# A change to a kernel

A Trainium2 kernel in raw Bass. Each change is traced through the code before it is run; then its result is given, and at the end why.

## The inputs

From the reference program:

~~~python
kernel_name = 'mk_prb_d1_jaxref_r4_bb15a5'
~~~

The reference program's inputs, by name, type and shape:

~~~text
L0_attn_x: float32 [2, 2048, 256]
L0_attn_w_down_q: float32 [128, 256]
L0_attn_w_down_kv: float32 [128, 256]
L0_attn_w_up_q: float32 [1024, 128]
L0_attn_w_up_k: float32 [1024, 128]
L0_attn_w_up_v: float32 [1024, 128]
L0_attn_w_out: float32 [256, 1024]
L0_attn_ln_scale: float32 [256]
L0_attn_ln_bias: float32 [256]
L0_ffn_router_w: float32 [256, 16]
L0_ffn_w_gate_up: float32 [16, 256, 512]
L0_ffn_w_down: float32 [16, 256, 256]
~~~

## The kernel

This version passes the check below. Parts that the changes do not touch are left out, as marked.

~~~python
from contextlib import ExitStack
import concourse.bass as bass
import numpy as np
from concourse import mybir
ALU = mybir.AluOpType
ACT = mybir.ActivationFunctionType
AX = mybir.AxisListType
F32 = mybir.dt.float32
F32R = mybir.dt.float32r
U32 = mybir.dt.uint32
P = 128
B, S, D = 2, 2048, 256
H, DH = 16, 64
E, F = 16, 256
LATENT = 128
TOKENS = B * S
TILES = TOKENS // P
CH = 512
CT = CH // P
KD = D // P
KT = S // P
QC = S // CH
EPS = 1e-5
SCALE = 1.0 / 8.0
PAIRS = B * H // 2
CHOICES = 2
SLOT_TILES = 80
assert SLOT_TILES >= CHOICES * TOKENS // P + E - 1
def need(eng, semaphore, value):
    if isinstance(value, int) and value <= 0:
        return
    eng.wait_ge(semaphore, value)
def within(n, total):
    return not isinstance(n, int) or 0 <= n < total
class Memory:
    def __init__(self, nc, ctx):
        self.nc, self.ctx = nc, ctx
    def sb(self, name, shape, dtype=F32):
        return self.ctx.enter_context(self.nc.sbuf_tensor(name, shape, dtype))
    def bank(self, name):
        return self.ctx.enter_context(self.nc.psum_tensor(name, [P, CH], F32))
    def sem(self, name):
        return self.ctx.enter_context(self.nc.semaphore(name))
def phase_norm(nc, x, wdq, wdkv, wuv, router, ln_scale, ln_bias, identity, iota, earlier, iota_tiles,
               v_scratch, xn_scratch, acc_scratch, slot_rows, cT, slots, weights, tile_expert):
    chunks = TOKENS // CH
    with ExitStack() as ctx:
# ... lines 48 to 66 left out
        EMPTY = SLOT_TILES // chunks
# ... lines 68 to 104 left out
        turned = m.sem("turned")
# ... lines 106 to 126 left out
        PICKS = 6
        VN = 2 * CT
        def rolled(eng, step):
            for n in range(4):
                step(n // 2, n % 2)
            with eng.Fori(2, chunks // 2) as i:
                for u in range(2):
                    step(i, u)
            step(chunks // 2, 0)
        def previous(i, u):
            return (i, 0) if u == 1 else (i - 1, 1)
        @block.sync
        def _(sp):
            def load(i, u):
                sp.dma_start(x_in[u][:, :, :], x_t[2 * i + u]).then_inc(x_loaded[u], 16)
            load(0, 0)
            load(0, 1)
            sp.dma_start(ident[:, :], identity).then_inc(weights_in, 16)
            sp.dma_start(scale_sb[:, :], ln_scale).then_inc(weights_in, 16)
            sp.dma_start(bias_sb[:, :], ln_bias).then_inc(weights_in, 16)
            sp.dma_start(wdq_sb[:, :, :], wdq.rearrange("(k p) c -> p k c", p=P)).then_inc(weights_in, 16)
            sp.dma_start(wdkv_sb[:, :, :], wdkv.rearrange("(k p) c -> p k c", p=P)).then_inc(weights_in, 16)
            sp.dma_start(wuv_sb[:, :], wuv).then_inc(weights_in, 16)
            sp.dma_start(router_sb[:, :, :], router.rearrange("(k p) e -> p k e", p=P)).then_inc(weights_in, 16)
            sp.dma_start(iota_sb[:, :], iota).then_inc(weights_in, 16)
            sp.dma_start(earlier_sb[:, :], earlier).then_inc(weights_in, 16)
            sp.dma_start(iota_tiles_sb[:, :], iota_tiles).then_inc(weights_in, 16)
            def norms(i, u, more):
                n = 2 * i + u
                sp.wait_ge(norm1, CT * (n + 1))
                sp.sem_inc(passed, 1)
                sp.dma_start(xn_scratch[n].rearrange("(j p) d -> p j d", p=P), xn[u][:, :, :]).then_inc(kept_x[u], 16)
                sp.wait_ge(acc_set, n + 1)
                sp.sem_inc(passed, 1)
                sp.dma_start(acc_scratch[:, bass.ds(CT * n, CT), :], res_c[u][:, :, :]).then_inc(kept_r[u], 16)
                if more:
                    load(i + 1, u)
            def products(i, u):
                n = 2 * i + u
                sp.wait_ge(latent_out, 2 * (n + 1))
                sp.sem_inc(passed, 1)
                sp.dma_start(cT[:, :, bass.ds(CH * n, CH)], c_c[u][:, :, :]).then_inc(kept_v[u], 16)
                sp.wait_ge(v_out, VN * (n + 1))
                sp.sem_inc(passed, 1)
                sp.dma_start(v_scratch[n], v_c[u][:, :, :, :]).then_inc(kept_v[u], 16)
            norms(0, 0, True)
            norms(0, 1, True)
            products(0, 0)
            with sp.Fori(1, chunks // 2 - 1) as i:
                for u in range(2):
                    norms(i, u, True)
                    products(*previous(i, u))
            for u in range(2):
                norms(chunks // 2 - 1, u, False)
                products(*previous(chunks // 2 - 1, u))
            products(chunks // 2 - 1, 1)
            for u in range(2):
                sp.wait_ge(kept_x[u], 16 * (chunks // 2))
                sp.wait_ge(kept_r[u], 16 * (chunks // 2))
                sp.wait_ge(kept_v[u], 32 * (chunks // 2))
        @block.vector
        def _(dve):
            STEPS = 2 * (2 * CT + 1)
            def pick(n):
                def wait(semaphore, value):
                    dve.wait_ge(semaphore, value)
                    dve.sem_inc(passed, 1)
# ... lines 194 to 232 left out
            def step(i, u):
                n = 2 * i + u
                if within(n, chunks):
                    dve.wait_ge(x_loaded[u], 16 * (i + 1))
                    need(dve, turned, 4 * (n - 1))
                    need(dve, acc_set, n - 1)
                    need(dve, kept_x[u], 16 * i)
                    norm(i, u, 0, x_in[u], xn[u], norm1)
                    dve.wait_ge(norm1, CT * (n + 1))
                    norm(i, u, 1, xn[u], xn2[u], norm2)
                    if isinstance(n, int) and n == 0:
                        dve.wait_ge(weights_in, 16 * 10)
                    need(dve, latent, 2 * (n - 1))
                    for k in range(KD):
                        dve.wait_ge(turned, 4 * n + 3 + k)
                        nc.vector.tensor_scalar(hT_c[u][:, k, :], t_bank[2 + k][:, :], scale_sb[:, k:k + 1],
                                                bias_sb[:, k:k + 1], ALU.mult, ALU.add).then_inc(evac_h, 1)
                if within(n - 1, chunks):
                    dve.wait_ge(routed, n)
                    if not within(n, chunks):
                        pick(n - 1)
                    nc.vector.tensor_copy(logits[:, :, :],
                                          c_bank[0][:, 0:CT * E].rearrange("p (j e) -> p j e", e=E)).then_inc(routed_out, 1)
                    if not within(n, chunks):
                        pick(n)
            rolled(dve, step)
            step = [0]
            def link(ins):
                step[0] += 1
                ins.then_inc(route, 1)
                dve.wait_ge(route, step[0])
# ... lines 264 to 303 left out
        def _(act):
            def step(i, u):
                n = 2 * i + u
                if within(n - 1, chunks):
                    i1, v = previous(i, u)
                    need(act, kept_v[v], 32 * i1)
                    need(act, v_done, VN * (n - 2))
                    for k in range(2):
                        act.wait_ge(latent, 2 * (n - 1) + 1 + k)
                        nc.scalar.activation(c_c[v][:, k, :], c_bank[k][:, :], ACT.Copy).then_inc(latent_out, 1)
                if within(n, chunks):
                    need(act, routed, n - 1)
                    for k in range(KD):
                        act.wait_ge(turned, 4 * n + 1 + k)
                        nc.scalar.activation(xnT_c[u][:, k, :], t_bank[k][:, :], ACT.Copy).then_inc(evac_x, 1)
                    act.dma_start(slot_rows.rearrange("(m p t) d -> m p (t d)", p=P, t=EMPTY)[n], zeros[:, :]).then_inc(cleared, 16)
                if within(n - 1, chunks):
                    for j in range(CT):
                        for half in range(2):
                            act.wait_ge(v_done, VN * (n - 1) + 2 * j + half + 1)
                            nc.scalar.activation(v_c[v][:, H // 2 * half:H // 2 * (half + 1), j, :],
                                                 v_bank[half][:, :].rearrange("p (h d) -> p h d", d=DH), ACT.Copy).then_inc(v_out, 1)
            act.wait_ge(zeros_set, 1)
            rolled(act, step)
            act.wait_ge(gap_set, chunks)
            nc.scalar.activation(ratio[:, :], gap[:, :], ACT.Exp).then_inc(ratio_set, 1)
            act.wait_ge(cleared, 16 * chunks)
        @block.gpsimd
        def _(pool):
            def step(i, u):
                n = 2 * i + u
                if not within(n, chunks):
                    return
                for which in range(2):
                    pool.wait_ge(small, (4 * CT + 2) * n + (which + 1) * (2 * CT + 1))
                    nc.gpsimd.tensor_tensor(rstd[:, which, :], var_eps[:, which, :], minus_half[:, :], ALU.pow
                                            ).then_inc(rstd_set, 1)
                pool.wait_ge(norm1, CT * (n + 1))
                need(pool, kept_r[u], 16 * i)
                nc.gpsimd.tensor_tensor(res_c[u][:, :, :], x_in[u][:, :, :], xn[u][:, :, :],
                                        ALU.add).then_inc(acc_set, 1)
            nc.gpsimd.memset(minus_half[:, :], -0.5).then_inc(half_set, 1)
            nc.gpsimd.memset(all_ones[:, :], 1.0).then_inc(half_set, 1)
            nc.gpsimd.memset(zeros[:, :], 0.0).then_inc(zeros_set, 1)
            pool.wait_ge(half_set, 2)
            rolled(pool, step)
        @block.tensor
        def _(pe):
            pe.wait_ge(weights_in, 16 * 10)
            def router_logits(n, v):
                need(pe, routed_out, n - 1)
                pe.wait_ge(evac_x, KD * n)
                for j in range(CT):
                    for k in range(KD):
                        mm = nc.tensor.matmul(c_bank[0][:, j * E:(j + 1) * E], xnT_c[v][:, k, j * P:(j + 1) * P],
                                              router_sb[:, k, :], start=(k == 0), stop=(k == KD - 1))
                mm.then_inc(routed, 1)
            def count_choices():
                pe.wait_ge(picked_set, PICKS * chunks)
                pe.wait_ge(evac_x, KD * chunks)
                for n, w in enumerate((earlier_sb, all_ones)):
                    nc.tensor.matmul(t_bank[n][:, :], w[:, :], both[:, :, :].rearrange("p t e -> p (t e)"), start=True, stop=True
                                     ).then_inc(counted, 1)
            def step(i, u):
                n = 2 * i + u
                _, v = previous(i, u)
                last = isinstance(n, int) and n == chunks
                if last:
                    pe.wait_ge(latent_out, 2 * (n - 1))
                    router_logits(n, v)
                    pe.wait_ge(half_set, 2)
                if within(n - 1, chunks):
                    need(pe, routed_out, n if last else n - 1)
                    pe.wait_ge(evac_h, KD * n)
                    for c, w in enumerate((wdq_sb, wdkv_sb)):
                        for k in range(KD):
                            mm = nc.tensor.matmul(c_bank[c][:, :], w[:, k, :], hT_c[v][:, k, :], start=(k == 0), stop=(k == KD - 1))
                        mm.then_inc(latent, 1)
                if within(n, chunks):
                    for which, (src, done, evac) in enumerate(((xn[u], norm1, evac_x), (xn2[u], norm2, evac_h))):
                        pe.wait_ge(done, CT * (n + 1))
                        for k in range(KD):
                            need(pe, evac, KD * (n - 1) + k + 1)
                            for j in range(CT):
                                mm = nc.tensor.transpose(t_bank[2 * which + k][:, j * P:(j + 1) * P],
                                                         src[:, j, k * P:(k + 1) * P], ident[:, :])
                            mm.then_inc(turned, 1)
                if within(n - 1, chunks):
                    pe.wait_ge(latent_out, 2 * n)
                    if last:
                        count_choices()
                    else:
                        router_logits(n, v)
                    for j in range(CT):
                        for half in range(2):
                            need(pe, v_out, VN * (n - 1) + 2 * (j - 1) + half + 1)
                            nc.tensor.matmul(v_bank[half][:, :], c_c[v][:, 1, j * P:(j + 1) * P],
                                             wuv_sb[:, half * CH:(half + 1) * CH], start=True, stop=True).then_inc(v_done, 1)
            rolled(pe, step)
def phase_experts(nc, w_gu, w_dn, w_qk, cos_t, sin_t, identity, xn_scratch, slot_rows, y_rows, qk_scratch,
                  cT, slots, tile_expert):
    PER = 16
    STEPS = PAIRS * 8
    FIRST = STEPS - SLOT_TILES
    assert FIRST == 3 * PER and SLOT_TILES % PER == 0 and E == PER
    with ExitStack() as ctx:
        m = Memory(nc, ctx)
        gu_sb = m.sb("gu_sb", [P, E, KD, 2 * F])
        dn_sb = m.sb("dn_sb", [P, E, F // P, D])
        qk_sb = [m.sb(f"qk_sb{u}", [P, 4, P]) for u in range(2)]
        ident = m.sb("ident2", [P, P])
        cos_sb = m.sb("cos_sb", [P, S])
        sin_sb = m.sb("sin_sb", [P, S])
        by_cos = [m.sb(f"by_cos{u}", [P, CH]) for u in range(2)]
        by_sin = [m.sb(f"by_sin{u}", [P, CH]) for u in range(2)]
        rot = [m.sb(f"rot{u}", [P, CH]) for u in range(2)]
        hi = [m.sb(f"hi{u}", [P, CH], F32R) for u in range(2)]
        lo = [m.sb(f"lo{u}", [P, CH], F32R) for u in range(2)]
        STAGES = 2
        stage = [m.sb(f"stage{n}", [P, CT, D]) for n in range(STAGES)]
        rows = [m.sb(f"rows{u}", [P, D]) for u in range(2)]
        rowsT = [m.sb(f"rowsT{u}", [P, KD, P]) for u in range(2)]
# ... lines 426 to 429 left out
        pr_bank = [m.bank(f"pr_bank{n}") for n in range(2)]
        xt_bank = m.bank("xt_bank")
        gu_bank = [m.bank(f"gu_bank{n}") for n in range(2)]
        gt_bank = m.bank("gt_bank")
        y_bank = m.bank("y_bank")
        tables_in = m.sem("tables_in")
        experts_in = m.sem("experts_in")
        passed2 = m.sem("passed2")
        w_in = [m.sem(f"w_in{u}") for u in range(2)]
        pr_done = m.sem("pr_done")
        mul_done = m.sem("mul_done")
        rot_done = m.sem("rot_done")
        hi_done = m.sem("hi_done")
        lo_done = m.sem("lo_done")
        stored = [m.sem(f"stored{u}") for u in range(2)]
        staged = [m.sem(f"staged{n}") for n in range(STAGES)]
        scattered = [m.sem(f"scattered{n}") for n in range(STAGES)]
        rows_in = [m.sem(f"rows_in{u}") for u in range(2)]
        xt_done = m.sem("xt_done")
        xt_set = m.sem("xt_set")
        g_done = m.sem("g_done")
# ... lines 451 to 454 left out
        y_done = m.sem("y_done")
        y_set = m.sem("y_set")
        y_kept = [m.sem(f"y_kept{u}") for u in range(2)]
        block = ctx.enter_context(nc.Block())
        def rolled(eng, step):
            def turn(i, tiles):
                for j in range(PER):
                    step(PER * i + j, i, j, tiles)
            turn(0, False)
            with eng.Fori(1, FIRST // PER) as i:
                turn(i, False)
            turn(FIRST // PER, True)
            with eng.Fori(FIRST // PER + 1, STEPS // PER - 1) as i:
                turn(i, True)
            turn(STEPS // PER - 1, True)
            for j in range(3):
                step(STEPS + j, STEPS // PER, j, True)
        def uses(i, j):
            return PER // 2 * i + j // 2 - FIRST // 2
        @block.sync
        def _(sp):
            def load_pair(pair, u):
                sp.dma_start(qk_sb[u][:, :, :], w_qk[pair % (H // 2)]).then_inc(w_in[u], 16)
            def load_rows(f, i, j):
                need(sp, xt_done, f - 1)
                sp.dma_start(rows[j % 2][:, :], slot_rows.rearrange("(t p) d -> t p d", p=P)[f]).then_inc(rows_in[j % 2], 16)
            load_pair(0, 0)
            sp.dma_start(cos_sb[:, :], cos_t).then_inc(tables_in, 16)
            sp.dma_start(sin_sb[:, :], sin_t).then_inc(tables_in, 16)
            sp.dma_start(ident[:, :], identity).then_inc(tables_in, 16)
            def step(s, i, j, tiles):
                u = j // 8 % 2
                f = s - FIRST
                if tiles and isinstance(f, int) and f == 0:
                    for n in range(STAGES):
                        sp.wait_ge(scattered[n], 16 * CHOICES * TILES // STAGES)
                    load_rows(0, i, j)
                    load_rows(1, i, j + 1)
                if within(s, STEPS):
                    if j % 8 == 2 and (not isinstance(i, int) or 2 * i + u + 1 < PAIRS):
                        need(sp, pr_done, 16 * (2 * i + u))
                        sp.sem_inc(passed2, 1)
                        load_pair(2 * i + u + 1, 1 - u)
                    at = slice(CH * (j % 4), CH * (j % 4 + 1))
                    sp.wait_ge(hi_done, s + 1)
                    sp.dma_start(qk_scratch[2 * i + u][:, 2 * (j % 8 // 4), at], hi[j % 2][:, :].bitcast(F32)).then_inc(stored[j % 2], 16)
                    sp.wait_ge(lo_done, s + 1)
                    sp.dma_start(qk_scratch[2 * i + u][:, 2 * (j % 8 // 4) + 1, at], lo[j % 2][:, :].bitcast(F32)).then_inc(stored[j % 2], 16)
                if tiles and within(f, SLOT_TILES) and within(f + 2, SLOT_TILES):
                    load_rows(f + 2, i, j)
                if tiles and within(f - 3, SLOT_TILES):
                    sp.wait_ge(y_set, f - 2)
                    sp.dma_start(y_rows.rearrange("(t p) d -> t p d", p=P)[f - 3], y[(j - 3) % 2][:, :]).then_inc(y_kept[(j - 3) % 2], 16)
            rolled(sp, step)
            for u in range(2):
                sp.wait_ge(stored[u], 32 * (STEPS // 2))
                sp.wait_ge(y_kept[u], 16 * (SLOT_TILES // 2))
        @block.tensor
        def _(pe):
            def step(s, i, j, tiles):
                u = j // 8 % 2
                f = s - FIRST
                if tiles and within(f - 1, SLOT_TILES):
                    gu_expert = pe.value_load(tile_expert[0:1, bass.ds(f - 1, 1)], min_val=0, max_val=E - 1)
                if tiles and within(f - 3, SLOT_TILES):
                    dn_expert = pe.value_load(tile_expert[0:1, bass.ds(f - 3, 1)], min_val=0, max_val=E - 1)
                if within(s, STEPS):
                    if j % 8 == 0:
                        pe.wait_ge(w_in[u], 16 * (i + 1))
                    sequence = (2 * i + u) // (H // 2)
                    for n in range(2):
                        need(pe, mul_done, 2 * (s - 1) + n + 1)
                        nc.tensor.matmul(pr_bank[n][:, :], qk_sb[u][:, 2 * (j % 8 // 4) + n, :],
                                         cT[:, j % 8 // 4, bass.ds(S * sequence + CH * (j % 4), CH)],
                                         start=True, stop=True).then_inc(pr_done, 1)
                if not tiles:
                    return
                if within(f, SLOT_TILES):
                    pe.wait_ge(tables_in, 48)
                    pe.wait_ge(rows_in[j % 2], 16 * (uses(i, j) + 1))
                    need(pe, xt_set, f)
                    for k in range(KD):
                        mm = nc.tensor.transpose(xt_bank[:, P * k:P * (k + 1)], rows[j % 2][:, P * k:P * (k + 1)], ident[:, :])
                    mm.then_inc(xt_done, 1)
                if within(f - 2, SLOT_TILES):
                    pe.wait_ge(gated_set, f - 1)
                    need(pe, gt_set, f - 2)
                    for k in range(F // P):
                        mm = nc.tensor.transpose(gt_bank[:, P * k:P * (k + 1)], gated[j % 2][:, P * k:P * (k + 1)], ident[:, :])
                    mm.then_inc(gt_done, 1)
                if within(f - 1, SLOT_TILES):
                    pe.wait_ge(experts_in, 32 * E)
                    pe.wait_ge(xt_set, f)
                    need(pe, gated_set, f - 2)
                    for k in range(KD):
                        mm = nc.tensor.matmul(gu_bank[(j - 1) % 2][:, :], rowsT[(j - 1) % 2][:, k, :],
                                              gu_sb[:, bass.ds(gu_expert, 1), k, :].rearrange("p e f -> p (e f)"),
                                              start=(k == 0), stop=(k == KD - 1))
                    mm.then_inc(g_done, 1)
                if within(f - 3, SLOT_TILES):
                    pe.wait_ge(gt_set, f - 2)
                    need(pe, y_set, f - 3)
                    for k in range(F // P):
                        mm = nc.tensor.matmul(y_bank[:, 0:D], gatedT[(j - 3) % 2][:, k, :],
                                              dn_sb[:, bass.ds(dn_expert, 1), k, :].rearrange("p e d -> p (e d)"),
                                              start=(k == 0), stop=(k == F // P - 1))
                    mm.then_inc(y_done, 1)
            rolled(pe, step)
        @block.scalar
        def _(act):
            act.wait_ge(tables_in, 48)
            act.wait_ge(w_in[0], 16)
            def step(s, i, j, tiles):
                f = s - FIRST
                if not tiles and (not isinstance(i, int) or i > 0) and j % 2 == 0:
                    e = PER // 2 * (i - 1) + j // 2
                    act.dma_start(gu_sb[:, bass.ds(e, 1), :, :], w_gu[:, bass.ds(e, 1), :, :]).then_inc(experts_in, 16)
                    act.dma_start(dn_sb[:, bass.ds(e, 1), :, :], w_dn[:, bass.ds(e, 1), :, :]).then_inc(experts_in, 16)
                if within(s - 1, STEPS):
                    v = (j - 1) % 2
                    act.wait_ge(rot_done, s)
                    need(act, lo_done, s - 2)
                    need(act, stored[v], 32 * (8 * i + (j - 1) // 2))
                    nc.scalar.activation(hi[v][:, :], rot[v][:, :], ACT.Copy).then_inc(hi_done, 1)
                if tiles and within(f - 2, SLOT_TILES):
                    act.wait_ge(gt_done, f - 1)
                    need(act, y_done, f - 3)
                    nc.scalar.activation(gatedT[j % 2][:, :, :], gt_bank[:, 0:F].rearrange("p (k t) -> p k t", t=P), ACT.Copy).then_inc(gt_set, 1)
                if tiles and within(f - 1, SLOT_TILES):
                    act.wait_ge(g_done, f)
                    need(act, gated_set, f - 2)
                    nc.scalar.activation(silu[(j - 1) % 2][:, :], gu_bank[(j - 1) % 2][:, 0:F], ACT.Silu).then_inc(silu_done, 1)
            rolled(act, step)
        @block.vector
        def _(dve):
            dve.wait_ge(tables_in, 48)
            def step(s, i, j, tiles):
                f = s - FIRST
                if within(s, STEPS):
                    need(dve, rot_done, s - 1)
                    at = slice(CH * (j % 4), CH * (j % 4 + 1))
                    for n, (out, table) in enumerate(((by_cos[j % 2], cos_sb), (by_sin[j % 2], sin_sb))):
                        dve.wait_ge(pr_done, 2 * s + n + 1)
                        nc.vector.tensor_tensor(out[:, :], pr_bank[n][:, :], table[:, at], ALU.mult).then_inc(mul_done, 1)
                if within(s - 1, STEPS):
                    v = (j - 1) % 2
                    dve.wait_ge(hi_done, s)
                    need(dve, stored[v], 32 * (8 * i + (j - 1) // 2))
                    nc.vector.tensor_tensor(lo[v][:, :], rot[v][:, :], hi[v][:, :], ALU.subtract).then_inc(lo_done, 1)
                if tiles and within(f, SLOT_TILES):
                    dve.wait_ge(xt_done, f + 1)
                    need(dve, g_done, f - 1)
                    nc.vector.tensor_copy(rowsT[j % 2][:, :, :], xt_bank[:, 0:D].rearrange("p (k t) -> p k t", t=P)).then_inc(xt_set, 1)
                if within(s, STEPS):
                    dve.wait_ge(mul_done, 2 * (s + 1))
                    need(dve, lo_done, s - 1)
                    need(dve, hi_done, s - 1)
                    nc.vector.tensor_tensor(rot[j % 2][:, :], by_cos[j % 2][:, :], by_sin[j % 2][:, :], ALU.add).then_inc(rot_done, 1)
                if tiles and within(f - 1, SLOT_TILES):
                    dve.wait_ge(silu_done, f)
                    need(dve, gt_done, f - 2)
                    nc.vector.tensor_tensor(gated[(j - 1) % 2][:, :], silu[(j - 1) % 2][:, :], gu_bank[(j - 1) % 2][:, F:2 * F], ALU.mult
                                            ).then_inc(gated_set, 1)
                if tiles and within(f - 3, SLOT_TILES):
                    dve.wait_ge(y_done, f - 2)
                    need(dve, y_kept[(j - 3) % 2], 16 * uses(i, j - 3))
                    nc.vector.tensor_copy(y[(j - 3) % 2][:, :], y_bank[:, 0:D]).then_inc(y_set, 1)
            rolled(dve, step)
        @block.gpsimd
        def _(pool):
            def scatter(n):
                u = n % STAGES
                pool.wait_ge(staged[u], 16 * (n // STAGES + 1))
                for t in range(CT):
                    for choice in range(CHOICES):
                        at = CT * n + t
                        nc.gpsimd.indirect_dma_start(slot_rows, bass.IndirectOffsetOnAxis(ap=slots[:, choice, at:at + 1], axis=0),
                                                     stage[u][:, t, :], None).then_inc(scattered[u], 16)
            for n in range(TILES // CT):
                u = n % STAGES
                if n >= STAGES:
                    pool.wait_ge(scattered[u], 16 * CHOICES * CT * (n // STAGES))
                pool.dma_start(stage[u][:, :, :], xn_scratch[n].rearrange("(j p) d -> p j d", p=P)).then_inc(staged[u], 16)
                if n > 0:
                    scatter(n - 1)
            scatter(TILES // CT - 1)
def phase_attention(nc, identity, row_mask, w_out, qk_scratch, v_scratch, acc_scratch, y_rows, slots, weights, out):
    GROUPS = PAIRS * QC
    PER = 2 * QC
    PAIRS_B = PAIRS // B
    PLAIN = KT - 3
    ADDS = PLAIN
    K_LOAD, V_LOAD = 16, 16 * QC
    with ExitStack() as ctx:
        m = Memory(nc, ctx)
        q_hl = m.sb("q_hl", [P, 2, S], F32R)
        k_hl = [m.sb(f"k_hl{w}", [P, 2, S], F32R) for w in range(2)]
# ... lines 652 to 670 left out
        def wide(name, banks):
            return ctx.enter_context(nc.psum_tensor(name, [P, banks, CH], F32))
# ... lines 673 to 678 left out
        q_in = [m.sem(f"q_in{n}") for n in range(QC)]
        k_in = [m.sem(f"k_in{w}") for w in range(2)]
# ... lines 681 to 704 left out
        block = ctx.enter_context(nc.Block())
        def rolled(eng, group):
            def turn(i, cs):
                for c in cs:
                    group(PER * i + c, i, c)
            turn(-1, (PER - 1,))
            turn(0, range(PER))
            with eng.Fori(1, GROUPS // PER - 1) as i:
                turn(i, range(PER))
            turn(GROUPS // PER - 1, range(PER))
            turn(GROUPS // PER, (0,))
        def after(i, c):
            return i + (c + 1) // PER, (c + 1) % PER
        def own(c, tile):
            return s_bank[(tile + c) % 2]
        @block.sync
        def _(sp):
            def load_q(pair, n):
                at = slice(CH * n, CH * (n + 1))
                sp.dma_start(q_hl[:, :, at].bitcast(F32), qk_scratch[pair][:, 0:2, at]).then_inc(q_in[n], 16)
            def load_k(pair, w):
                sp.dma_start(k_hl[w][:, :, :].bitcast(F32), qk_scratch[pair][:, 2:4, :]).then_inc(k_in[w], 16)
            def load_v(pair, w):
                b, pair_of_b = pair // PAIRS_B, pair % PAIRS_B
                for c in range(QC):
                    sp.dma_start(v_sb[w][:, :, CT * c:CT * (c + 1), :].rearrange("p h j d -> p h (j d)"),
                                 v_scratch[QC * b + c][:, bass.ds(2 * pair_of_b, 2), :, :].rearrange("p h j d -> p h (j d)")
                                 ).then_inc(v_in[w], 16)
            def load_w(pair, w):
                sp.dma_start(w_pair[w][:, :], w_out.rearrange("(h p) n -> h p n", p=P)[pair % PAIRS_B]).then_inc(w_in[w], 16)
            load_q(0, 0)
            load_k(0, 0)
            sp.dma_start(ident[:, :], identity).then_inc(consts_in, 16)
            sp.wait_ge(mask_clear, 1)
            sp.sem_inc(passed4, 1)
            for u in range(2):
                sp.dma_start(mask_sb[DH * u:DH * u + CT, :, :], row_mask.rearrange("m (t q) -> m t q", q=P)).then_inc(consts_in, 16)
            for n in (1, 2, 3):
                load_q(0, n)
            load_v(0, 0)
            load_w(0, 0)
            sp.dma_start(acc[:, :, :], acc_scratch).then_inc(acc_in, 16)
            load_k(1, 1)
            load_v(1, 1)
            load_w(1, 1)
            def turn(i, last):
                for w in range(2):
                    if last and w == 1:
                        return
                    for n in range(QC):
                        sp.wait_ge(s_done, KT * (2 * QC * i + QC * w + n + 1))
                        sp.sem_inc(passed4, 1)
                        load_q(2 * i + w + 1, n)
                    if not last:
                        sp.wait_ge(pv_done, KT * (2 * QC * i + QC * w + QC))
                        sp.sem_inc(passed4, 1)
                        load_k(2 * i + w + 2, w)
                        load_v(2 * i + w + 2, w)
                        sp.wait_ge(op_done, 2 * QC * i + QC * w + QC)
                        sp.sem_inc(passed4, 1)
                        load_w(2 * i + w + 2, w)
            with sp.Fori(0, PAIRS // 2 - 1) as i:
                turn(i, False)
            turn(PAIRS // 2 - 1, True)
            out_t = out.rearrange("(t p) d -> p t d", p=P)
            for n in range(B * QC):
                last = GROUPS // B * (n // QC + 1) - QC + n % QC
                tiles = slice(CT * n, CT * (n + 1))
                sp.wait_ge(acc_done3, last + 1)
                sp.wait_ge(mixed, CHOICES * CT * (n + 1))
                sp.dma_start(out_t[:, tiles, :], acc[:, tiles, :]).then_inc(out_done, 16)
            sp.wait_ge(out_done, 16 * B * QC)
        @block.tensor
        def _(pe):
            def maxima(i, c, s):
# ... lines 780 to 782 left out
                if s == 0 and slot == 0:
                    pe.wait_ge(k_in[w], K_LOAD * (i + 1))
                if s == 0:
                    pe.wait_ge(q_in[slot], 16 * (2 * i + w + 1))
                need(pe, max_done, KT * (PER * i + c) + s - 1)
                for u in range(2):
                    head = slice(DH * u, DH * (u + 1))
# ... lines 790 to 811 left out
            def values(g, i, c, s):
                w = c // QC
                if s == 0:
                    pe.wait_ge(exp_done, KT * (g + 1) - 1)
                    if c % QC == 0:
                        pe.wait_ge(v_in[w], V_LOAD * (i + 1))
                if s == KT - 1:
                    pe.wait_ge(exp_done, KT * (g + 1))
# ... lines 820 to 869 left out
        def _(act):
            def group(g, i, c):
                if not within(g, GROUPS):
                    return
                for s in range(KT):
                    need(act, pv_done, KT * (g - 1) + s + 1)
                    if s < PLAIN:
                        need(act, add_done, ADDS * (g - 1) + max(s, 1))
                    else:
                        need(act, pair_done, 2 * (g - 1) + (1 if s < KT - 1 else 2))
                    act.wait_ge(s_done, KT * g + s + 1)
                    nc.scalar.activation(probs[:, 2 * s:2 * s + 2, :], own(c, s)[:, :, :], ACT.Exp, scale=SCALE
                                         ).then_inc(exp_done, 1)
                act.wait_ge(pv_done, KT * (g + 1))
                need(act, norm_done, g)
                nc.scalar.activation(o_raw[:, :], own(c, 0)[:, 0, :], ACT.Copy).then_inc(o_out, 1)
            rolled(act, group)
# ... lines 887 to 891 left out
            def maxima(g, s):
                dve.wait_ge(a_done, KT * (g + 1) + s + 1)
                nc.vector.tensor_reduce(maxes[:, :, s // 4, s % 4:s % 4 + 1], a_bank[s % 2][:, :, :], AX.X, ALU.max
                                        ).then_inc(max_done, 1)
# ... lines 896 to 912 left out
            def normalise(g, c):
                dve.wait_ge(rsum_set, 3 * g)
                need(dve, op_done, g - 1)
                nc.vector.tensor_tensor(normed[:, :], own(c, 1)[:, 0, :], o_raw[:, :], ALU.mult).then_inc(norm_done, 1)
# ... lines 917 to 969 left out
        @block.gpsimd
        def _(pool):
            def group(g, i, c):
                if not within(g, GROUPS):
                    return
                choice, tile = c % 2, CT * i + c // 2
                need(pool, mixed, g - 1)
                need(pool, fetched[choice], 16 * tile)
                nc.gpsimd.tensor_copy(slot_now[choice][:, :], slots[:, choice, bass.ds(tile, 1)]).then_inc(slot_set, 1)
                pool.wait_ge(slot_set, g + 1)
                pool.sem_inc(passed3, 1)
                nc.gpsimd.indirect_dma_start(y_in[choice][:, :], None, y_rows, bass.IndirectOffsetOnAxis(ap=slot_now[choice][:, :], axis=0)
                                             ).then_inc(fetched[choice], 16)
                need(pool, l_done, g - 1)
                total = sums[c % 2]
                for n in range(1, PLAIN + 1):
                    if n < PLAIN:
                        pool.wait_ge(exp_done, KT * g + n + 1)
                        term = probs[:, 2 * n:2 * n + 2, :]
                    else:
                        pool.wait_ge(pair_done, 2 * (g + 1))
                        term = pair_sum[:, :, :]
                    if n > 1:
                        pool.wait_ge(add_done, ADDS * g + n - 1)
                    nc.gpsimd.tensor_tensor(total[:, :, :], probs[:, 0:2, :] if n == 1 else total[:, :, :], term, ALU.add
                                            ).then_inc(add_done, 1)
            nc.gpsimd.memset(mask_sb[:, :, :], 0.0).then_inc(mask_clear, 1)
            nc.gpsimd.memset(ones_row[:, :].bitcast(F32), 1.0).then_inc(consts_set, 1)
            rolled(pool, group)
def program(nc, x, wdq, wdkv, w_qk, wuv, w_out, ln_scale, ln_bias, router, w_gu, w_dn,
            identity, iota, earlier, iota_tiles, row_mask, cos_t, sin_t, out):
    def scratch(name, shape):
        return nc.dram_tensor(name, shape, F32).ap()
    v_scratch = scratch("v_scratch", (TOKENS // CH, P, H, CT, DH))
    qk_scratch = scratch("qk_scratch", (PAIRS, P, 4, S))
    xn_scratch = scratch("xn_scratch", (TOKENS // CH, CH, D))
    acc_scratch = scratch("acc_scratch", (P, TILES, D))
    slot_rows = scratch("slot_rows", (SLOT_TILES * P, D))
    y_rows = scratch("y_rows", (SLOT_TILES * P, D))
    with ExitStack() as ctx:
        slots = ctx.enter_context(nc.sbuf_tensor("slots", [P, CHOICES, TILES], U32))
        weights = ctx.enter_context(nc.sbuf_tensor("weights", [P, CHOICES, TILES], F32))
        with ExitStack() as inner:
            cT = inner.enter_context(nc.sbuf_tensor("cT", [P, 2, TOKENS], F32))
            tile_expert = inner.enter_context(nc.sbuf_tensor("tile_expert", [1, SLOT_TILES], mybir.dt.int32))
# ... lines 1015 to 1019 left out
def rotary_tables():
    inv_freq = 1.0 / 10000.0 ** (np.arange(0, DH, 2, dtype=np.float32) / DH)
    freqs = np.outer(np.arange(S, dtype=np.float32), inv_freq)
    cos = np.concatenate([np.cos(freqs), np.cos(freqs)], -1)[:, ::2]
    sin = np.concatenate([np.sin(freqs), np.sin(freqs)], -1)[:, ::2]
    c, s = cos.T.astype(np.float32), sin.T.astype(np.float32)
    return np.concatenate([c, c, c, c]), np.concatenate([-s, s, -s, s])
def kernel(**inputs):
    import concourse.bacc as _bacc
    from concourse.bass_utils import run_bass_kernel_spmd as _run
    a = {n.removeprefix("L0_"): np.asarray(v) for n, v in inputs.items()}
    def rows_of_heads(w, flip):
        r = w.reshape(H // 2, 2, DH // 2, 2, LATENT)
        r = r[:, :, :, ::-1] if flip else r
        return r.transpose(0, 4, 1, 3, 2).reshape(H // 2, LATENT, P)
    up_q, up_k = a["attn_w_up_q"], a["attn_w_up_k"]
    cos_t, sin_t = rotary_tables()
    arrays = {
        "x": a["attn_x"].reshape(TOKENS, D),
        "wdq": a["attn_w_down_q"].T,
        "wdkv": a["attn_w_down_kv"].T,
        "w_qk": np.stack([rows_of_heads(w, f) for w in (up_q, up_k) for f in (False, True)], axis=2),
        "wuv": a["attn_w_up_v"].T,
        "w_out": a["attn_w_out"].T,
        "ln_scale": a["attn_ln_scale"].reshape(KD, P).T,
        "ln_bias": a["attn_ln_bias"].reshape(KD, P).T,
        "router": a["ffn_router_w"],
        "w_gu": a["ffn_w_gate_up"].reshape(E, KD, P, 2 * F).transpose(2, 0, 1, 3),
        "w_dn": a["ffn_w_down"].reshape(E, F // P, P, D).transpose(2, 0, 1, 3),
        "identity": np.eye(P, dtype=np.float32),
        "iota": np.tile(np.arange(E, dtype=np.float32), (P, 1)),
        "earlier": np.triu(np.ones((P, P), np.float32), 1),
        "iota_tiles": np.repeat(np.arange(SLOT_TILES, dtype=np.float32), E)[None],
        "row_mask": np.repeat(np.eye(CT, dtype=np.float32), P, axis=1),
        "cos_t": cos_t,
        "sin_t": sin_t,
    }
    nc = _bacc.Bacc("TRN2", target_bir_lowering=False, num_devices=1)
    feeds, args = {}, []
    for name, array in arrays.items():
        feeds[f"in_{name}"] = np.ascontiguousarray(array)
        args.append(nc.dram_tensor(f"in_{name}", array.shape, F32, kind="ExternalInput").ap())
    args.append(nc.dram_tensor("out_0", (TOKENS, D), F32, kind="ExternalOutput").ap())
    program(nc, *args)
    r = _run(nc, [feeds], core_ids=[0])
    return r.results[0]["out_0"].reshape(B, S, D)
~~~

## The check

Each version is built for the chip and then run in the instruction-level simulator with its race detector on. The run must end, and the outputs must be finite and agree with the reference within bounds. A version can fail by a data race, a semaphore race, a deadlock, NaN or inf, wrong values, a read of memory that it has not written, or a refusal by the build. The simulator fills memory that was never written with NaN and refuses most reads of bytes that still belong to an earlier tile.

## Change 1, to the kernel above

~~~diff
--- before.py
+++ after.py
@@ -410,13 +410,12 @@
         m = Memory(nc, ctx)
         gu_sb = m.sb("gu_sb", [P, E, KD, 2 * F])
         dn_sb = m.sb("dn_sb", [P, E, F // P, D])
-        qk_sb = [m.sb(f"qk_sb{u}", [P, 4, P]) for u in range(2)]
+        qk_sb = [m.sb(f"qk_sb{u}", [P, 2, P]) for u in range(2)]
         ident = m.sb("ident2", [P, P])
         cos_sb = m.sb("cos_sb", [P, S])
         sin_sb = m.sb("sin_sb", [P, S])
-        by_cos = [m.sb(f"by_cos{u}", [P, CH]) for u in range(2)]
+        turned = [m.sb(f"turned{u}", [P, CH]) for u in range(2)]
         by_sin = [m.sb(f"by_sin{u}", [P, CH]) for u in range(2)]
-        rot = [m.sb(f"rot{u}", [P, CH]) for u in range(2)]
         hi = [m.sb(f"hi{u}", [P, CH], F32R) for u in range(2)]
         lo = [m.sb(f"lo{u}", [P, CH], F32R) for u in range(2)]
         STAGES = 2
@@ -437,7 +436,9 @@
         passed2 = m.sem("passed2")
         w_in = [m.sem(f"w_in{u}") for u in range(2)]
         pr_done = m.sem("pr_done")
-        mul_done = m.sem("mul_done")
+        flip_done = m.sem("flip_done")
+        cos_done = m.sem("cos_done")
+        sin_done = m.sem("sin_done")
         rot_done = m.sem("rot_done")
         hi_done = m.sem("hi_done")
         lo_done = m.sem("lo_done")
@@ -460,8 +461,7 @@
             def turn(i, tiles):
                 for j in range(PER):
                     step(PER * i + j, i, j, tiles)
-            turn(0, False)
-            with eng.Fori(1, FIRST // PER) as i:
+            for i in range(FIRST // PER):
                 turn(i, False)
             turn(FIRST // PER, True)
             with eng.Fori(FIRST // PER + 1, STEPS // PER - 1) as i:
@@ -492,7 +492,7 @@
                     load_rows(1, i, j + 1)
                 if within(s, STEPS):
                     if j % 8 == 2 and (not isinstance(i, int) or 2 * i + u + 1 < PAIRS):
-                        need(sp, pr_done, 16 * (2 * i + u))
+                        need(sp, pr_done, 8 * (2 * i + u))
                         sp.sem_inc(passed2, 1)
                         load_pair(2 * i + u + 1, 1 - u)
                     at = slice(CH * (j % 4), CH * (j % 4 + 1))
@@ -522,11 +522,10 @@
                     if j % 8 == 0:
                         pe.wait_ge(w_in[u], 16 * (i + 1))
                     sequence = (2 * i + u) // (H // 2)
-                    for n in range(2):
-                        need(pe, mul_done, 2 * (s - 1) + n + 1)
-                        nc.tensor.matmul(pr_bank[n][:, :], qk_sb[u][:, 2 * (j % 8 // 4) + n, :],
-                                         cT[:, j % 8 // 4, bass.ds(S * sequence + CH * (j % 4), CH)],
-                                         start=True, stop=True).then_inc(pr_done, 1)
+                    need(pe, lo_done, s - 1)
+                    nc.tensor.matmul(pr_bank[j % 2][:, :], qk_sb[u][:, j % 8 // 4, :],
+                                     cT[:, j % 8 // 4, bass.ds(S * sequence + CH * (j % 4), CH)],
+                                     start=True, stop=True).then_inc(pr_done, 1)
                 if not tiles:
                     return
                 if within(f, SLOT_TILES):
@@ -566,16 +565,22 @@
             act.wait_ge(w_in[0], 16)
             def step(s, i, j, tiles):
                 f = s - FIRST
-                if not tiles and (not isinstance(i, int) or i > 0) and j % 2 == 0:
-                    e = PER // 2 * (i - 1) + j // 2
-                    act.dma_start(gu_sb[:, bass.ds(e, 1), :, :], w_gu[:, bass.ds(e, 1), :, :]).then_inc(experts_in, 16)
-                    act.dma_start(dn_sb[:, bass.ds(e, 1), :, :], w_dn[:, bass.ds(e, 1), :, :]).then_inc(experts_in, 16)
+                if not tiles and s % 3 == 0:
+                    e = s // 3
+                    act.dma_start(gu_sb[:, e:e + 1, :, :], w_gu[:, e:e + 1, :, :]).then_inc(experts_in, 16)
+                    act.dma_start(dn_sb[:, e:e + 1, :, :], w_dn[:, e:e + 1, :, :]).then_inc(experts_in, 16)
                 if within(s - 1, STEPS):
                     v = (j - 1) % 2
                     act.wait_ge(rot_done, s)
                     need(act, lo_done, s - 2)
                     need(act, stored[v], 32 * (8 * i + (j - 1) // 2))
-                    nc.scalar.activation(hi[v][:, :], rot[v][:, :], ACT.Copy).then_inc(hi_done, 1)
+                    nc.scalar.activation(hi[v][:, :], pr_bank[v][:, :], ACT.Copy).then_inc(hi_done, 1)
+                if within(s, STEPS):
+                    act.wait_ge(pr_done, s + 1)
+                    need(act, sin_done, s - 1)
+                    for half in range(2):
+                        to, at = slice(P // 2 * half, P // 2 * (half + 1)), slice(P // 2 * (1 - half), P // 2 * (2 - half))
+                        nc.scalar.activation(turned[j % 2][to, :], pr_bank[j % 2][at, :], ACT.Copy).then_inc(flip_done, 1)
                 if tiles and within(f - 2, SLOT_TILES):
                     act.wait_ge(gt_done, f - 1)
                     need(act, y_done, f - 3)
@@ -584,67 +589,77 @@
                     act.wait_ge(g_done, f)
                     need(act, gated_set, f - 2)
                     nc.scalar.activation(silu[(j - 1) % 2][:, :], gu_bank[(j - 1) % 2][:, 0:F], ACT.Silu).then_inc(silu_done, 1)
+                if tiles and within(f - 3, SLOT_TILES):
+                    act.wait_ge(y_done, f - 2)
+                    need(act, y_kept[(j - 3) % 2], 16 * uses(i, j - 3))
+                    nc.scalar.activation(y[(j - 3) % 2][:, :], y_bank[:, 0:D], ACT.Copy).then_inc(y_set, 1)
             rolled(act, step)
         @block.vector
         def _(dve):
             dve.wait_ge(tables_in, 48)
             def step(s, i, j, tiles):
                 f = s - FIRST
-                if within(s, STEPS):
-                    need(dve, rot_done, s - 1)
-                    at = slice(CH * (j % 4), CH * (j % 4 + 1))
-                    for n, (out, table) in enumerate(((by_cos[j % 2], cos_sb), (by_sin[j % 2], sin_sb))):
-                        dve.wait_ge(pr_done, 2 * s + n + 1)
-                        nc.vector.tensor_tensor(out[:, :], pr_bank[n][:, :], table[:, at], ALU.mult).then_inc(mul_done, 1)
+                if within(s - 1, STEPS):
+                    v = (j - 1) % 2
+                    dve.wait_ge(sin_done, s)
+                    dve.wait_ge(cos_done, s)
+                    nc.vector.tensor_tensor(pr_bank[v][:, :], pr_bank[v][:, :], by_sin[v][:, :], ALU.add).then_inc(rot_done, 1)
+                if tiles and within(f, SLOT_TILES):
+                    dve.wait_ge(xt_done, f + 1)
+                    need(dve, g_done, f - 1)
+                    nc.vector.tensor_copy(rowsT[j % 2][:, :, :], xt_bank[:, 0:D].rearrange("p (k t) -> p k t", t=P)).then_inc(xt_set, 1)
                 if within(s - 1, STEPS):
                     v = (j - 1) % 2
                     dve.wait_ge(hi_done, s)
                     need(dve, stored[v], 32 * (8 * i + (j - 1) // 2))
-                    nc.vector.tensor_tensor(lo[v][:, :], rot[v][:, :], hi[v][:, :], ALU.subtract).then_inc(lo_done, 1)
-                if tiles and within(f, SLOT_TILES):
-                    dve.wait_ge(xt_done, f + 1)
-                    need(dve, g_done, f - 1)
-                    nc.vector.tensor_copy(rowsT[j % 2][:, :, :], xt_bank[:, 0:D].rearrange("p (k t) -> p k t", t=P)).then_inc(xt_set, 1)
+                    nc.vector.tensor_tensor(lo[v][:, :], pr_bank[v][:, :], hi[v][:, :], ALU.subtract).then_inc(lo_done, 1)
                 if within(s, STEPS):
-                    dve.wait_ge(mul_done, 2 * (s + 1))
-                    need(dve, lo_done, s - 1)
-                    need(dve, hi_done, s - 1)
-                    nc.vector.tensor_tensor(rot[j % 2][:, :], by_cos[j % 2][:, :], by_sin[j % 2][:, :], ALU.add).then_inc(rot_done, 1)
+                    at = slice(CH * (j % 4), CH * (j % 4 + 1))
+                    dve.wait_ge(flip_done, 2 * (s + 1))
+                    nc.vector.tensor_tensor(pr_bank[j % 2][:, :], pr_bank[j % 2][:, :], cos_sb[:, at], ALU.mult).then_inc(cos_done, 1)
                 if tiles and within(f - 1, SLOT_TILES):
                     dve.wait_ge(silu_done, f)
                     need(dve, gt_done, f - 2)
                     nc.vector.tensor_tensor(gated[(j - 1) % 2][:, :], silu[(j - 1) % 2][:, :], gu_bank[(j - 1) % 2][:, F:2 * F], ALU.mult
                                             ).then_inc(gated_set, 1)
-                if tiles and within(f - 3, SLOT_TILES):
-                    dve.wait_ge(y_done, f - 2)
-                    need(dve, y_kept[(j - 3) % 2], 16 * uses(i, j - 3))
-                    nc.vector.tensor_copy(y[(j - 3) % 2][:, :], y_bank[:, 0:D]).then_inc(y_set, 1)
             rolled(dve, step)
         @block.gpsimd
         def _(pool):
-            def scatter(n):
-                u = n % STAGES
-                pool.wait_ge(staged[u], 16 * (n // STAGES + 1))
-                for t in range(CT):
-                    for choice in range(CHOICES):
-                        at = CT * n + t
-                        nc.gpsimd.indirect_dma_start(slot_rows, bass.IndirectOffsetOnAxis(ap=slots[:, choice, at:at + 1], axis=0),
-                                                     stage[u][:, t, :], None).then_inc(scattered[u], 16)
-            for n in range(TILES // CT):
-                u = n % STAGES
-                if n >= STAGES:
-                    pool.wait_ge(scattered[u], 16 * CHOICES * CT * (n // STAGES))
-                pool.dma_start(stage[u][:, :, :], xn_scratch[n].rearrange("(j p) d -> p j d", p=P)).then_inc(staged[u], 16)
-                if n > 0:
-                    scatter(n - 1)
-            scatter(TILES // CT - 1)
+            def load_stage(n):
+                pool.dma_start(stage[n % STAGES][:, :, :], xn_scratch[n].rearrange("(j p) d -> p j d", p=P)).then_inc(staged[n % STAGES], 16)
+            def scatter(at):
+                n, u = at // CT, at // CT % STAGES
+                if at % CT == 0:
+                    pool.wait_ge(staged[u], 16 * (n // STAGES + 1))
+                for choice in range(CHOICES):
+                    nc.gpsimd.indirect_dma_start(slot_rows, bass.IndirectOffsetOnAxis(ap=slots[:, choice, at:at + 1], axis=0),
+                                                 stage[u][:, at % CT, :], None).then_inc(scattered[u], 16)
+            def step(s, i, j, tiles):
+                if not tiles and s < TILES:
+                    n = s // CT - 1
+                    if s % CT == 2 and n >= 0 and n + STAGES < TILES // CT:
+                        pool.wait_ge(scattered[n % STAGES], 16 * CHOICES * CT * (n // STAGES + 1))
+                        load_stage(n + STAGES)
+                    scatter(s)
+                if within(s, STEPS):
+                    at = slice(CH * (j % 4), CH * (j % 4 + 1))
+                    pool.wait_ge(flip_done, 2 * (s + 1))
+                    need(pool, rot_done, s - 1)
+                    nc.gpsimd.tensor_tensor(by_sin[j % 2][:, :], turned[j % 2][:, :], sin_sb[:, at], ALU.mult).then_inc(sin_done, 1)
+            for n in range(STAGES):
+                load_stage(n)
+            pool.wait_ge(tables_in, 48)
+            rolled(pool, step)
 def phase_attention(nc, identity, row_mask, w_out, qk_scratch, v_scratch, acc_scratch, y_rows, slots, weights, out):
     GROUPS = PAIRS * QC
     PER = 2 * QC
     PAIRS_B = PAIRS // B
     PLAIN = KT - 3
     ADDS = PLAIN
-    K_LOAD, V_LOAD = 16, 16 * QC
+    HD = DH // 2
+    QUARTERS = [(slice(DH * u + HD * odd, DH * u + HD * (odd + 1)), slice(DH * odd + HD * u, DH * odd + HD * (u + 1)))
+                for u in range(2) for odd in range(2)]
+    Q_LOAD, K_LOAD, V_LOAD = 64, 64, 16 * QC
     with ExitStack() as ctx:
         m = Memory(nc, ctx)
         q_hl = m.sb("q_hl", [P, 2, S], F32R)
@@ -721,9 +736,11 @@
         def _(sp):
             def load_q(pair, n):
                 at = slice(CH * n, CH * (n + 1))
-                sp.dma_start(q_hl[:, :, at].bitcast(F32), qk_scratch[pair][:, 0:2, at]).then_inc(q_in[n], 16)
+                for to, rows in QUARTERS:
+                    sp.dma_start(q_hl[to, :, at].bitcast(F32), qk_scratch[pair][rows, 0:2, at]).then_inc(q_in[n], 16)
             def load_k(pair, w):
-                sp.dma_start(k_hl[w][:, :, :].bitcast(F32), qk_scratch[pair][:, 2:4, :]).then_inc(k_in[w], 16)
+                for to, rows in QUARTERS:
+                    sp.dma_start(k_hl[w][to, :, :].bitcast(F32), qk_scratch[pair][rows, 2:4, :]).then_inc(k_in[w], 16)
             def load_v(pair, w):
                 b, pair_of_b = pair // PAIRS_B, pair % PAIRS_B
                 for c in range(QC):
@@ -783,7 +800,7 @@
                 if s == 0 and slot == 0:
                     pe.wait_ge(k_in[w], K_LOAD * (i + 1))
                 if s == 0:
-                    pe.wait_ge(q_in[slot], 16 * (2 * i + w + 1))
+                    pe.wait_ge(q_in[slot], Q_LOAD * (2 * i + w + 1))
                 need(pe, max_done, KT * (PER * i + c) + s - 1)
                 for u in range(2):
                     head = slice(DH * u, DH * (u + 1))
@@ -1023,22 +1040,20 @@
     cos = np.concatenate([np.cos(freqs), np.cos(freqs)], -1)[:, ::2]
     sin = np.concatenate([np.sin(freqs), np.sin(freqs)], -1)[:, ::2]
     c, s = cos.T.astype(np.float32), sin.T.astype(np.float32)
-    return np.concatenate([c, c, c, c]), np.concatenate([-s, s, -s, s])
+    return np.concatenate([c, c, c, c]), np.concatenate([-s, -s, s, s])
 def kernel(**inputs):
     import concourse.bacc as _bacc
     from concourse.bass_utils import run_bass_kernel_spmd as _run
     a = {n.removeprefix("L0_"): np.asarray(v) for n, v in inputs.items()}
-    def rows_of_heads(w, flip):
-        r = w.reshape(H // 2, 2, DH // 2, 2, LATENT)
-        r = r[:, :, :, ::-1] if flip else r
-        return r.transpose(0, 4, 1, 3, 2).reshape(H // 2, LATENT, P)
+    def rows_of_heads(w):
+        return w.reshape(H // 2, 2, DH // 2, 2, LATENT).transpose(0, 4, 3, 1, 2).reshape(H // 2, LATENT, P)
     up_q, up_k = a["attn_w_up_q"], a["attn_w_up_k"]
     cos_t, sin_t = rotary_tables()
     arrays = {
         "x": a["attn_x"].reshape(TOKENS, D),
         "wdq": a["attn_w_down_q"].T,
         "wdkv": a["attn_w_down_kv"].T,
-        "w_qk": np.stack([rows_of_heads(w, f) for w in (up_q, up_k) for f in (False, True)], axis=2),
+        "w_qk": np.stack([rows_of_heads(w) for w in (up_q, up_k)], axis=2),
         "wuv": a["attn_w_up_v"].T,
         "w_out": a["attn_w_out"].T,
         "ln_scale": a["attn_ln_scale"].reshape(KD, P).T,
~~~

### Trace

1. Hunks in order.
 - Buffers: `qk_sb` is [P,2,P]; `by_cos` becomes `turned`; `rot` is gone.
 - Semaphores: `mul_done` is replaced by `flip_done`, `cos_done`, `sin_done`.
 - `rolled`: turns 0 to 2 are unrolled in Python.
 - SP: the pair-load gate becomes `8 * (2 * i + u)`.
 - PE: one matmul per step into `pr_bank[j % 2]`, gated by `lo_done`.
 - ACT: expert loads at `s % 3 == 0`, `hi` from PSUM, two half copies into `turned`, and the `y` copy.
 - DVE: cos product and sum in place in `pr_bank`, `lo` from it; the `y` copy leaves.
 - Pool: scatter spread over steps; the sine product is added.
 - Attention: `QUARTERS` loads, `Q_LOAD`, `K_LOAD` 64.
 - Host: row order and sine signs.

2. Buffers. Each of the two sets loses 2 x 512 bytes per partition in `qk_sb` (half of 4 x 128 fp32) and `rot` frees 2 KiB, while `turned` equals `by_cos`. SBUF use falls. PSUM keeps the seven named banks. `turned` is a semaphore in `phase_norm` and tensors `turned0`, `turned1` here, in different functions.

3. Loop. STEPS = 16*8 = 128, FIRST = 48, PER = 16. Turns 0, 1, 2 give s = 0..47 as integers; turn 3 is s = 48..63; `Fori(4, 7)` covers 64..111; turn 7 is 112..127; then s = 128..130. Does any integer-only test see a symbol? `not tiles and s % 3 == 0` and `not tiles and s < TILES` short-circuit on `tiles`, which is True in the `Fori`. Closed.

4. Expert loads: s = 0, 3, ..., 45 gives e = 0..15, 32 per expert, 512 in all; PE waits `32 * E` = 512. All sixteen are loaded.

5. Pair loads. At block p = 2i+u, j = 2, SP overwrites `qk_sb[1 - u]`, last read in block p-1. Eight matmuls per block make 8p the count after block p-1. For p = 1 the wait is 8; for p = 15 the load is skipped. The host stack is (8, 128, 2, 128), matching the tile, with index 0 for q and 1 for k, and `cT` uses the same index.

6. PE reuse of a bank. Step s writes `pr_bank[s % 2]`, used by step s-2. `need(pe, lo_done, s - 1)` covers lo of s-2, the last reader. Were ACT's `hi` and the half copies done by then? `lo` waits `hi_done` s-1 for that index, `hi` waits `rot_done`, and rot follows `cos_done`, which follows `flip_done`. The chain orders every access to the bank. At s = 0 and 1 nothing earlier exists and the need is skipped.

7. Bank collisions. The PSUM page of the Trainium skill makes any overlap of two engines on one bank and quadrant an error, reads included. In step s DVE runs rot(s-1) on bank (s-1)%2 while ACT may be waiting for it; ACT's half copies (s) are on the other bank. Could ACT still read halves of s while DVE multiplies by cosine? `dve.wait_ge(flip_done, 2 * (s + 1))` needs both copies. `lo`(s-1) waits for `hi`. Each bank has one user at a time.

8. Operand rules. DVE instructions read `pr_bank` plus one SBUF operand, one PSUM input each, and the sum and the cosine product write fp32 to PSUM, a 4-byte dtype as the same page requires. Pool's product uses `turned`, `sin_sb`, `by_sin`, all SBUF. ACT reads partitions 64:128 and writes 0:64, and the reverse: 64-partition operands starting at 0 or 64. The Trainium skill does not forbid a different start for output and input on ScalarE. In-place DVE operands coincide exactly, element for element, so no partial overlap arises.

9. Same-engine reads. The DVE page of the skill says draining does not protect a same-engine read after write. rot(s-1) waits `cos_done` s; `lo`(s-1) waits `hi_done`, which follows `rot_done`. Both are semaphore waits.

10. SBUF reuse. `turned[s % 2]` is rewritten after `sin_done` s-1, the product of s-2. `by_sin[s % 2]` is rewritten after `rot_done` s-1, the sum of s-2. `hi[v]` for index s-1 waits lo of s-3 and `stored`: at s = 16, j = 0, v = 1 the count is 32*(16/2 - 1) for i = 1, that is 32*7, and seven odd steps precede index 15. `lo` uses the same count.

11. Deadlock. Within step s, PE's matmul needs DVE step s-1. ACT `hi` needs rot, DVE's first instruction, which needs Pool step s-1. ACT's halves need PE step s. DVE `lo` needs ACT `hi`; cosine needs ACT's halves. Expert part: PE tile f needs `xt_set` f, `gated_set` f-1, `gt_set` f-2 and `y_set` f-3, all produced in step f-1 or earlier, the last now by ACT. ACT's `y` needs `y_done` f-2 from PE step f and `y_kept` from SP step s-2. That SP step needs hi and lo of s-2, made in step s-1. No arrow points forward into a cycle. At s = 130, f-3 = 79 finishes the last tile.

12. Moved `y`. `y_bank` is read by ACT after `y_done`, and PE rewrites after `y_set`. SP stores after `y_set` f-2. Removed waits on DVE moved with the copy. `rowsT`, `gated` and `silu` keep `g_done`, `gt_done` and `gated_set`.

13. Scatter. TILES = 32, eight chunks. Chunks 0 and 1 are loaded at the start. At s = 6, n = 0: wait `scattered[0]` 128 = 8 DMAs x 16, all issued at s = 0..3; load chunk 2. At s = 14, n = 2: 256, with chunk 4's scatters beginning only at s = 16, so no later increment can fill the count. At s = 26 chunk 7 is loaded; s = 30 is excluded. `scatter(8)` waits `staged[0]` 32. SP waits 512 on each semaphore at f = 0, equal to four chunks x 128. Pool's scatters do not wait on SP. Closed by equal totals.

14. Layout. The host puts rows at 64*odd + 32*head + d. Halves swapped exchange odd and even. Signs [-s,-s,s,s] give even*c - odd*s and odd*c + even*s, as before. `QUARTERS` sends 64*odd+32*u to 64*u+32*odd, the old head-major order. Scores therefore see the old rows.

15. Attention counts. Four DMAs x 16 = 64 per load; waits use 64*(2i+w+1) and 64*(i+1). Can a later load fill an earlier wait? SP reloads only after `s_done` or `pv_done` of the groups that already passed those waits. The interior of `maxima` and `scores` is partly left out; the printed waits are the changed ones, and the gating is unchanged.

16. Weighing. No fault was found. The riskiest new access is PE's overwrite of `pr_bank` after four accesses by two engines; `need(pe, lo_done, s - 1)` with `lo`'s wait on `hi_done` closes it. Some residual risk lies in ACT's half-shifted copies and the unseen lines. The forecast is a pass.

Verdict before the run: it passes the check (chance of passing: 90 in 100).

### Result

The version deadlocked.

~~~text
DeadlockException: Deadlock detected!
simulate(): machine quiescent with 10 timeline(s) still parked — deadlock:
  Core 0: DVE waits for PE, PE waits for SP, SP waits for DVE.
  The program has branches, so an instruction said to be still to come may never run.
  Core 0: DVE is stuck at I-7558 (TensorCopy, kernel.py:610): xt_done (Sem152) is 0 and must be >= 1. PE I-2638 (Matmult, kernel.py:536) would add 1, but comes 1 instruction after I-2637, where PE is stuck; 47 more instructions would add to it.
  Core 0: PE is stuck at I-2637 (Matmult, kernel.py:536): rows_in0 (Sem150) is 0 and must be >= 16. SP I-1812 (DMACopy, kernel.py:480) would add 16, but comes 2 instructions after I-1809, where SP is stuck; 23 more instructions would add to it.
  Core 0: SP is stuck at I-1809 (DMACopy, kernel.py:502): lo_done (Sem143) is 47 and must be >= 48. DVE I-7561 (TensorTensor, kernel.py:615) would add 1, but comes 2 instructions after I-7558, where DVE is stuck; 48 more instructions would add to it.
  Core 0: ACT is stuck at I-6216 (EventSemaphore, just before kernel.py:577): rot_done (Sem141) is 48 and must be >= 49. DVE I-7566 (TensorTensor, kernel.py:606) would add 1, but comes 5 instructions after I-7558, where DVE is stuck; 47 more instructions would add to it.
  Core 0: PL is stuck at I-8738 (EventSemaphore, just before kernel.py:648): flip_done (Sem138)
~~~

## Trying a fix

SP holds at `lo_done` 47 of 48 in step 47, because lo of index 47 is made in DVE step 48. There DVE first waits `xt_done` 1 for the `rowsT` copy of tile 0. PE would give it after `rows_in0` reaches 16, but SP issues `load_rows(0, i, j)` only in step 48, after its stores of step 47. That closes the ring. The change put `lo` behind `rowsT`; the kernel had it in front. The repair can let `lo`(47) finish without tile 0. Putting the `lo` block back between the sum and the `rowsT` copy does so and keeps the new data path. ACT's wait for `rot_done` 49 is a consequence; Pool's line is cut after `flip_done`. Later tiles have rows issued two steps ahead, and the `y` move repeats no such slip.

~~~diff
--- before.py
+++ after.py
@@ -605,8 +605,4 @@
                     dve.wait_ge(cos_done, s)
                     nc.vector.tensor_tensor(pr_bank[v][:, :], pr_bank[v][:, :], by_sin[v][:, :], ALU.add).then_inc(rot_done, 1)
-                if tiles and within(f, SLOT_TILES):
-                    dve.wait_ge(xt_done, f + 1)
-                    need(dve, g_done, f - 1)
-                    nc.vector.tensor_copy(rowsT[j % 2][:, :, :], xt_bank[:, 0:D].rearrange("p (k t) -> p k t", t=P)).then_inc(xt_set, 1)
                 if within(s - 1, STEPS):
                     v = (j - 1) % 2
@@ -614,4 +610,8 @@
                     need(dve, stored[v], 32 * (8 * i + (j - 1) // 2))
                     nc.vector.tensor_tensor(lo[v][:, :], pr_bank[v][:, :], hi[v][:, :], ALU.subtract).then_inc(lo_done, 1)
+                if tiles and within(f, SLOT_TILES):
+                    dve.wait_ge(xt_done, f + 1)
+                    need(dve, g_done, f - 1)
+                    nc.vector.tensor_copy(rowsT[j % 2][:, :, :], xt_bank[:, 0:D].rearrange("p (k t) -> p k t", t=P)).then_inc(xt_set, 1)
                 if within(s, STEPS):
                     at = slice(CH * (j % 4), CH * (j % 4 + 1))
~~~

In DVE step 48 the sum, ACT's `hi` and then `lo` need nothing of tile 0. `lo_done` reaches 48, SP enters step 48, and rows 0 and 1 are loaded without waiting for the `rowsT` copy. Every wait keeps its count, and no space is added. The `stored` counts come from SP steps at least two back, so the earlier `lo` closes no new ring. A fault in the later phases, which this run never reached, is the main risk; a pass is likely. Chance of passing: 90 in 100.

The patched version passed the check.

The pass confirms the cause: the ring is gone with `lo` ahead of the copy, though the patched version was not run on a chip. Tile 1's rows are issued in SP step 48, one step ahead of PE's use in step 49; rows are issued two steps ahead only from tile 2 on. The patch cures the fault and keeps the new data path. It gives up one possible overlap: the `rowsT` copy now stands behind DVE's wait for ACT's `hi`. The ring could also be cut at SP's first row loads, which use nothing made in step 47.

## Why change 1 failed

An engine's stream is in order, so a wait moved ahead of an increment withholds it from every other engine. If the wait's own supply depends on that increment, neither can come. The kernel before the change placed the increment first. The Trainium skill's PSUM page calls VectorE's queue strict FIFO, and its page on debugging hangs names unsatisfiable waits as a cause, so a chip would hang too.

The trace in hindsight. Step 11 went wrong. It listed what PE tile f needs as `xt_set`, `gated_set`, `gt_set` and `y_set`, and left out `pe.wait_ge(rows_in[j % 2], 16 * (uses(i, j) + 1))`. It also ran DVE as sum, `lo`, cosine, without the `rowsT` copy that stood between the first two. "No arrow points forward into a cycle" is therefore false. Step 1 had not recorded that swap either.

Step 13 met SP at f = 0 but checked only the `scattered` totals, not what SP must pass first. One trip at s = 48 across DVE, PE and SP would have shown it.

Step 13's "Pool's scatters do not wait on SP" is false as well, since `pool.wait_ge(tables_in, 48)` stands ahead of them and SP fills it, though that wait closes no cycle. Step 16 counts four accesses to `pr_bank` where there are six: two half copies, the cosine product, the sum, `hi` and `lo`.

To carry over. When a change reorders blocks within one engine's step, list for each wait moved ahead of an increment which engine supplies it, and trace the first trip at which it becomes active, here the first tile, whose load sits behind another queue's wait for that increment.
